# A change to a kernel

A Trainium2 kernel in raw Bass. Each change is traced through the code before it is run; then its result is given, and at the end why.

## The inputs

From the reference program:

~~~python
kernel_name = 'mk_xattn_ffn_d4_seqx_r8_7108c0'
~~~

The reference program's inputs, by name, type and shape:

~~~text
x: float32 [4, 512, 128]
ctx_1024: float32 [4, 77, 128]
mask_BxS2_bk0: bool [4, 77]
L0_xattn_Wq: float32 [128, 1024]
L0_xattn_Wk: float32 [128, 1024]
L0_xattn_Wv: float32 [128, 1024]
L0_xattn_Wo: float32 [1024, 128]
L0_xattn_bo: float32 [128]
L0_ffn_norm_weight: float32 [128]
L0_ffn_gate_weight: bfloat16 [8, 128]
L0_ffn_gate_bias: bfloat16 [8]
L0_ffn_mlp1_weight: bfloat16 [8, 256, 128]
L0_ffn_mlp1_bias: bfloat16 [8, 256]
L0_ffn_mlp2_weight: bfloat16 [8, 128, 128]
L0_ffn_mlp2_bias: bfloat16 [8, 128]
L1_xattn_wq_w: float32 [128, 128]
L1_xattn_wq_b: float32 [128]
L1_xattn_wk_w: float32 [128, 128]
L1_xattn_wk_b: float32 [128]
L1_xattn_wv_w: float32 [128, 128]
L1_xattn_wv_b: float32 [128]
L1_xattn_dense_w: float32 [128, 128]
L1_xattn_dense_b: float32 [128]
L1_ffn_Wr: float32 [128, 8]
L1_ffn_W1: float32 [8, 128, 512]
L1_ffn_W2: float32 [8, 512, 128]
L2_xattn_W: float32 [128, 256]
L2_xattn_b: float32 [128]
L2_ffn_W1: float32 [8, 128, 512]
L2_ffn_b1: float32 [8, 512]
L2_ffn_W2: float32 [8, 512, 128]
L2_ffn_b2: float32 [8, 128]
L3_xattn_W: float32 [128, 128]
L3_xattn_b: float32 [128]
L3_ffn_gate_w: float32 [8, 128]
L3_ffn_w1: float32 [8, 128, 128]
L3_ffn_w2: float32 [8, 128, 128]
L3_ffn_w3: float32 [8, 128, 128]
L3_ffn_w1s: float32 [1, 128, 128]
L3_ffn_w2s: float32 [1, 128, 128]
L3_ffn_w3s: float32 [1, 128, 128]
~~~

## The kernel

This version passes the check below. Parts that the changes do not touch are left out, as marked.

~~~python
import numpy as np
import concourse.bass as bass
from concourse import mybir
from contextlib import ExitStack
F32 = mybir.dt.float32
BF16 = mybir.dt.bfloat16
U8 = mybir.dt.uint8
U32 = mybir.dt.uint32
I32 = mybir.dt.int32
ALU = mybir.AluOpType
ACT = mybir.ActivationFunctionType
AXX = mybir.AxisListType.X
P = 128
B, SEQ, D = 4, 512, 128
G, J = B, SEQ // P
T = G * J
M = 77
H = 16
# ... lines 19 to 23 left out
E = 8
F = 512
FC = F // P
CAP = T * P // E
LN_EPS = 1e-5
# ... lines 29 to 37 stand in the diff
SIGNALS |= {k: [(s, G) for s in STAGES if s != "f2"] for k in ("xt", "xte")}
SIGNALS |= {k: [(s, 1) for s in STAGES] for k in ("ve", "rstd")}
SIGNALS |= {"nv": [(s, 2) for s in STAGES]}
SIGNALS |= {k: [(s, 3 * T) for s in HEADED] + [("a3", G)] for k in ("sc", "sub", "pt")}
SIGNALS |= {k: [(s, T) for s in HEADED] + [("a2", G), ("a3", G)] for k in ("out",)}
# ... lines 43 to 64 stand in the diff
class Steps:
    def __init__(self, eng, sem, base=0):
        self.eng, self.sem, self.base, self.n = eng, sem, base, 0
    def __call__(self, ins):
        self.n += 1
        ins.then_inc(self.sem, 1)
        self.eng.wait_ge(self.sem, self.base + self.n)
def build(nc, A, out):
    ctx = ExitStack()
    with ctx:
        def sb(name, shape, dt=F32):
            return ctx.enter_context(nc.sbuf_tensor(name, shape, dt))
        sems = {}
        def sem(name):
            stage, _, signal = name.partition("_")
            if stage in STAGES and signal in SIGNALS:
                name = signal
            if name not in sems:
                sems[name] = ctx.enter_context(nc.semaphore(name))
            return sems[name]
        def at(name, n):
            stage, _, signal = name.partition("_")
            base = 1 if name in FROM_ONE or (stage in STAGES and signal in FROM_ONE) else 0
            for s, count in SIGNALS.get(signal, ()) if stage in STAGES else ():
                if s == stage:
                    return sem(name), n + base
# ... lines 91 to 96 stand in the diff
        grpque = sb("grpque", [P, 2, J, P])
        grpT = grpque[:, 0, :, :]
        queT = grpque[:, 1, :, :]
        xc = grpque[:, :, :, :].rearrange("p a j n -> p (a j n)").bitcast(BF16).rearrange("p (t d) -> p t d", t=T)
        nrm = xnT[:, 0:2, :].rearrange("p a n -> p (a n)").bitcast(BF16).rearrange("p (t d) -> p t d", t=T)
        nT = xnT[:, 2:4, :].rearrange("p a n -> p (a n)").bitcast(BF16).rearrange("p (g n) -> p g n", g=G)
        ident = sb("ident", [P, P])
        identb = sb("identb", [P, P], BF16)
# ... lines 105 to 119 left out
        w13_l3 = R2[:, 0:9 * 256].rearrange("p (e n) -> p e n", e=9)
        w2_l3 = R2[:, 9 * 256:9 * 384].rearrange("p (e n) -> p e n", e=9)
# ... lines 122 to 130 left out
        prbf = prb[:, :, :].rearrange("p a n -> p (a n)")
        kvT1 = prbf[:, 0:2 * B * M].rearrange("p (a n) -> p a n", a=2)
        vblk = prbf[:, 640:640 + 2 * HM].rearrange("p (a n) -> p a n", a=2)
# ... lines 134 to 140 stand in the diff
        res1 = R2[:, 5504:5504 + T * D].rearrange("p (k n) -> p k n", k=T)
        srt2 = R3[:, 0:NBLK * D].rearrange("p (k n) -> p k n", k=NBLK)
        res2 = R3[:, NBLK * D:2 * NBLK * D].rearrange("p (k n) -> p k n", k=NBLK)
        srtT = prbf[:, 0:NBLK * P]
        hid1 = prbf[:, 2048:2048 + 2 * FC * 256].rearrange("p (a c n) -> p a c n", a=2, c=FC)
        hid2 = prbf[:, NBLK * P:NBLK * P + 2 * FC * P].rearrange("p (a c n) -> p a c n", a=2, c=FC)
        back = prbf[:, 0:T * D].rearrange("p (t n) -> p t n", t=T)
        mlpl = prT[:, 1, 0:2 * SEQ].rearrange("p (a n) -> p a n", a=2)
# ... lines 149 to 156 left out
        m1T = sb("m1T", [P, E * 2, P], BF16)
        m2r = prT[:, 0, 0:512].bitcast(BF16).rearrange("p (e n) -> p e n", e=E)
        m2T = sb("m2T", [P, E, P])
        wsel1 = m1T[:, :, :].rearrange("p a n -> p (a n)").bitcast(F32).rearrange("p (a n) -> p a n", a=2)
        wsel2 = m2T[:, :, :].rearrange("p (a c) n -> p a c n", a=2)
        b2pair = R2[:, 7552:7552 + E * D].rearrange("p (e n) -> p e n", e=E)
        m1br = sb("m1br", [E, 2 * P], BF16)
        m1bT = sb("m1bT", [P, 2, E])
        b1r = sb("b1r", [E * FC, P])
        b1T = sb("b1T", [P, E * FC])
        nwB = sb("nwB", [P, D])
# ... lines 168 to 176 left out
        onesb = sb("onesb", [P, P], BF16)
# ... lines 178 to 182 left out
        mean = sb("mean", [P, T])
        ve = sb("ve", [P, T])
        rstd = sb("rstd", [P, T])
        mx = sb("mx", [P, 2, H])
# ... lines 187 to 194 stand in the diff
        tA = sb("tA", [P, T, E])
        gs = sb("gs", [P, 12, T])
        gi = sb("gi", [P, T], I32)
        oh = sb("oh", [P, 2, T, E])
# ... lines 199 to 207 left out
        tab = sb("tab", [P, 2, NBLK])
        tabi = sb("tabi", [P, NBLK, 2], I32)
# ... lines 210 to 216 stand in the diff
        outs1 = nc.dram_tensor("outs1", [T * P, D], F32, kind="Internal").ap()
        rows2 = nc.dram_tensor("rows2", [NBLK * P, D], F32, kind="Internal").ap()
        outs2 = nc.dram_tensor("outs2", [NBLK * P, D], F32, kind="Internal").ap()
        vwd = nc.dram_tensor("vwd", [B, HM, D], F32, kind="Internal").ap()
        bank = [ctx.enter_context(nc.psum_tensor(f"bank{i}", [P, 512], F32)) for i in range(8)]
        def b4(i):
            return bank[i][:, :].rearrange("p (j n) -> p j n", j=4)
        def bb(i):
            return bank[i][:, :].bitcast(BF16).rearrange("p (j n) -> p j n", j=8)
# ... lines 226 to 239 left out
        def _(sp):
# ... lines 241 to 253 left out
            sp.dma_start(w3r[:, 0:2, :], A["L2_xattn_W"].rearrange("p (a n) -> p a n", a=2)).then_inc(sem("ld_w3"), 16)
            sp.dma_start(w3r[:, 2, :], A["L3_xattn_W"]).then_inc(sem("ld_w3"), 16)
            sp.dma_start(gw3r[:, :], A["L3_ffn_gate_w"]).then_inc(sem("ld_small"), 16)
# ... lines 257 to 264 stand in the diff
            sp.dma_start(gbB[:, :], A["L0_ffn_gate_bias"].rearrange("(a n) -> a n", a=1).partition_broadcast(P)
                         ).then_inc(sem("ld_later"), 16)
            sp.dma_start(maskw[:, :], A["mask_BxS2_bk0"].rearrange("(a n) -> a n", a=1).partition_broadcast(P)
                         ).then_inc(sem("ld_later"), 16)
# ... lines 269 to 306 left out
            def sorted_rows(name, n_it, rows, srt, res, outs, per):
                sp.wait_ge(*at(name + "_put", 16 * T))
# ... lines 309 to 323 stand in the diff
        @block.gpsimd
        def _(pool):
# ... lines 326 to 340 left out
            c(pool.affine_select(out=lower[:, :], in_=onesb[:, :], compare_op=ALU.is_gt, fill=0.0,
                                 base=0, pattern=[[1, P]], channel_multiplier=-1))
# ... lines 343 to 347 left out
            c(pool.tensor_copy(tok[:, :], i32[:, 0:T]))
# ... lines 349 to 356 stand in the diff
                pool.wait_ge(*at(name + "_ve", 1))
                pool.tensor_tensor(rstd[:, :], ve[:, :], nhalf[:, :], ALU.pow).then_inc(sem(name + "_rstd"), 1)
            def attention(name, bias):
                def scale(g, j):
# ... lines 361 to 386 left out
# ... lines 387 to 394 stand in the diff
            def dispatch(name, rows, outs):
                pool.wait_ge(*at(name + "_idx", 1))
                pool.wait_ge(*at("zeroed", 16 * NZERO))
                for t in range(T):
                    pool.indirect_dma_start(out=rows, out_offset=bass.IndirectOffsetOnAxis(ap=idx[:, 0, t:t + 1], axis=0),
                                            in_=xn[:, t, :], in_offset=None).then_inc(sem(name + "_put"), 16)
            def collect(name, n, outs):
                pool.wait_ge(*at(name + "_yst", 16 * n))
# ... lines 403 to 409 stand in the diff
            pool.tensor_copy(b2first[:, :], b2pair[:, 0, :]).then_inc(sem("b2p"), 1)
# ... lines 411 to 427 left out
        def _(pe):
# ... lines 429 to 437 left out
            def mm(o, l, r, start=True, stop=True):
                return pe.matmul(o, l, r, start=start, stop=stop)
# ... lines 440 to 590 left out
            for g in range(G):
                pe.wait_ge(*at("f0_xte", g + 1))
                for j in range(J):
# ... lines 594 to 624 stand in the diff
# ... lines 625 to 640 left out
                def up(i, a):
                    pe.wait_ge(*at("f1_w1", 2 * i + a + 1))
                    for q in range(2):
                        if later(i):
                            pe.wait_ge(*at("f1_h", 4 * i + 2 * a + q - 3))
                        for c in range(2):
                            r = mm(bank[2 * a + q][:, c * CAP:(c + 1) * CAP],
                                   wsel1[:, a, (2 * q + c) * P:(2 * q + c + 1) * P],
                                   srtT[:, 0:T * P].rearrange("p (u n) -> p u n", n=CAP)[:, 2 * i + a, :])
                        r.then_inc(sem("f1_up"), 1)
                def down(i, a, last=False):
                    pe.wait_ge(*at("f1_w2", 2 * i + a + 1))
                    pe.wait_ge(*at("f1_h", 4 * i + 2 * a + 2))
                    if later(i):
                        pe.wait_ge(*at("f1_y", 2 * i + a - 1))
                    for r in range(2):
                        for c in range(FC):
                            x = mm(b4(4 + a)[:, r, :], hid1[:, a, c, r * P:(r + 1) * P], wsel2[:, a, c, :],
                                   c == 0, c == FC - 1)
                    x.then_inc(sem("f1_dn"), 1)
# ... lines 661 to 669 left out
            def experts2():
                def up(k, a):
                    pe.wait_ge(*at("f2_w1", 2 * k + a + 1))
                    if later(k):
                        pe.wait_ge(*at("f2_h", 2 * k + a - 1))
                    for c in range(FC):
                        r = mm(b4(a)[:, c, :], wsel1[:, a, c * P:(c + 1) * P],
                               srtT[:, :].rearrange("p (k n) -> p k n", n=P)[:, k, :])
                    r.then_inc(sem("f2_up"), 1)
# ... lines 679 to 689 stand in the diff
                down(0, 0)
# ... lines 691 to 714 left out
            rank("f2")
# ... lines 716 to 722 stand in the diff
                pe.wait_ge(*at("a3_qe", g))
                mm(bank[6][:, :], w3T[:, 2, :], xnT[:, g, :]).then_inc(sem("a3_q"), 1)
# ... lines 725 to 742 left out
            for t in range(T):
                if t % J == 0:
# ... lines 745 to 790 stand in the diff
# ... lines 791 to 858 left out
            def group_buffer(name, g, used, n):
                act.wait_ge(*at(used, n))
                act.activation(grpT[:, :, :].rearrange("p j n -> p (j n)"), xnT[:, g, :], ACT.Copy
                               ).then_inc(sem(name + "_gt"), 1)
# ... lines 863 to 903 left out
            for g in range(G):
                act.wait_ge(*at("f0_xt", g + 1))
                act.activation(nT[:, g, :], bb(6 + g % 2)[:, 0:4, :].rearrange("p j n -> p (j n)"), ACT.Copy
# ... lines 907 to 919 stand in the diff
                act.activation(lg[:, :, :], lg[:, :, :], ACT.Exp).then_inc(sem(name + "_gexp"), 1)
# ... lines 921 to 959 left out
            with act.Fori(0, G) as g:
                act.wait_ge(*at("a3_q", g + 1))
                act.wait_ge(*at("a3_sc", g))
                act.activation(queT[:, :, :].rearrange("p j n -> p (j n)"), bank[6][:, :], ACT.Relu,
                               bias=cols[:, 3:4]).then_inc(sem("a3_qe"), 1)
# ... lines 965 to 968 left out
# ... lines 969 to 999 stand in the diff
                return ap.unsqueeze(ax).to_broadcast(shape)
            def one(ap, t):
                return ap.unsqueeze(2)[:, t, :]
            def copy_at(o, i):
                return dve.tensor_scalar(o, i, 1.0, None, ALU.mult)
# ... lines 1005 to 1028 left out
                              ).then_inc(sem("rowc"), 1)
# ... lines 1030 to 1036 stand in the diff
                    i.then_inc(sem(name + "_st"), 1)
# ... lines 1038 to 1052 left out
                elif name == "f2":
# ... lines 1054 to 1063 stand in the diff
                def soft(g, j, first):
# ... lines 1065 to 1111 left out
            dve.wait_ge(*at("ld_x", 16))
# ... lines 1113 to 1119 stand in the diff
                c(dve.tensor_tensor(tA[:, :, :], tA[:, :, :], bc3(iota[:, :], [P, T, E], 1), ALU.mult))
# ... lines 1121 to 1130 left out
            for t in range(T):
                i = dve.tensor_tensor_reduce(nrm[:, t, :], xc[:, t, :], xc[:, t, :], 1.0, 0.0,
                                             ALU.mult, ALU.add, gs[:, 4, t:t + 1])
# ... lines 1134 to 1143 stand in the diff
            c(dve.tensor_tensor(lgb[:, :, :], bank[5][:, 0:T * E].rearrange("p (t e) -> p t e", t=T),
                                bc3(gbB[:, :], [P, T, E], 1), ALU.add))
            dve.tensor_copy(lg[:, :, :], lgb[:, :, :]).then_inc(sem("f0_lge"), 1)
# ... lines 1147 to 1153 left out
            for a in range(2):
# ... lines 1155 to 1195 stand in the diff
                dve.tensor_copy(lg[:, :, :], bank[5][:, 0:T * E].rearrange("p (t e) -> p t e", t=T)
# ... lines 1197 to 1216 left out
                c(dve.tensor_copy(tA[:, :, :], bank[4][:, 0:T * E].rearrange("p (t e) -> p t e", t=T)))
# ... lines 1218 to 1231 stand in the diff
            top(c, lg[:, :, :], oh[:, 0, :, :], 2)
# ... lines 1233 to 1257 left out
            with dve.Fori(1, E // 2) as i:
                weights1(i, 0)
                result1(i - 1, 0)
                weights1(i, 1)
# ... lines 1262 to 1269 stand in the diff
                dve.tensor_tensor(grp(X[:, :, :], g), b4(g), grp(X[:, :, :], g), ALU.add).then_inc(sem("a2_x"), 1)
            norm("f2", lambda g: dve.wait_ge(*at("a2_x", g + 1)))
# ... lines 1272 to 1308 left out
            dve.tensor_copy(tabi[:, :, 1], tab[:, 1, :]).then_inc(sem("tabi"), 1)
            dve.wait_ge(*at("tabi", 1))
# ... lines 1311 to 1337 stand in the diff
                p3 = prb[:, 0, 0:J * M].rearrange("p (j m) -> p j m", j=J)
                c = Steps(dve, sem("a3_c"), 3 * g)
# ... lines 1340 to 1348 left out
                for j in range(J):
                    dve.scalar_tensor_tensor(X[:, J * g + j, :], b4(2)[:, j, :], gs[:, 2, j:j + 1],
                                             X[:, J * g + j, :], ALU.mult, ALU.add).then_inc(sem("a3_x"), 1)
            norm("f3", lambda g: dve.wait_ge(*at("a3_x", T)))
            c = Steps(dve, sem("f3_ch"))
# ... lines 1354 to 1381 stand in the diff
# ... lines 1382 to 1399 left out
~~~

## The check

Each version is built for the chip and then run in the instruction-level simulator with its race detector on. The run must end, and the outputs must be finite and agree with the reference within bounds. A version can fail by a data race, a semaphore race, a deadlock, NaN or inf, wrong values, a read of memory that it has not written, or a refusal by the build. The simulator fills memory that was never written with NaN and refuses most reads of bytes that still belong to an earlier tile. The race detector takes semaphore waits and drains, with what follows from them, as order. Queue order serves between TensorE's matmuls and transposes, except in the row-tile case below; on another engine it does not order a compute instruction's write after an earlier compute instruction's read, whatever the distance. It also counts as data races, when nothing orders them, two engines on one PSUM bank and 32-partition quadrant, reads included; two matmuls from different row tiles of one tiling mode into one bank and quadrant; and two Pool instructions in which different Q7 cores both read or both write the same 16 partitions, the cores being counted from each operand's start partition. A wait on an engine's compute instruction covers its earlier compute instructions. Most reads of SBUF or PSUM bytes last written under another tensor's name are refused, padding included.

## Change 1, to the kernel above

~~~diff
--- before.py
+++ after.py
@@ -29,9 +29,10 @@
 LIMIT, ALPHA = 7.0, 1.702
 MASKED = -1e30
 NZERO = T // 4 + 6
-NCONST = 20
+NCONST = 24
 NBLK = (T * P + E * (P - 1)) // P
-NU = 5 * J
+NU = G + E * G
+C3 = 3 * E
 STAGES = ["a0", "f0", "a1", "f1", "a2", "f2", "a3", "f3"]
 HEADED = ["a0", "a1"]
 SIGNALS = {k: [(s, G) for s in STAGES] for k in ("st", "ln")}
@@ -43,22 +44,23 @@
 SIGNALS |= {k: [(s, T) for s in HEADED] for k in ("sm", "rs", "p")}
 SIGNALS |= {"mx": [(s, 3 * T) for s in HEADED], "exp": [("a0", T), ("a1", T), ("a3", G)],
             "pte": [("a0", 4 * T), ("a1", 4 * T), ("a3", G)], "xb": [("a0", G), ("a1", G), ("a2", G)],
-            "x": [("a0", T), ("f0", G), ("a1", T), ("a2", G), ("a3", T), ("f3", T)],
+            "x": [("a0", T), ("f0", G), ("a1", T), ("a2", G), ("a3", T), ("f3", 2 * G)],
             "q": [("a1", G), ("a3", G)], "qe": [("a1", G), ("a3", G)],
             "lg": [("f0", 1), ("f1", 1), ("f3", 1)], "lge": [("f0", 1), ("f1", 1), ("f3", 1)],
             "gap": [("f0", 1), ("f1", 1), ("a3", G), ("f3", 1)], "gexp": [("f0", 1), ("f1", 1), ("f3", 1)],
-            "acc": [("f0", E * G)],
-            "dn": [("f0", E * G), ("f1", E), ("f2", 2 * NBLK), ("f3", NU * G)],
-            "up": [("f0", E * G), ("f1", 2 * E), ("f2", 2 * NBLK), ("f3", NU * G)],
+            "cs": [("f0", 1), ("f3", 1)], "ct": [("f0", 2), ("f3", 2)], "cte": [("f0", 2), ("f3", 2)],
+            "dn": [("f0", E * G), ("f1", E), ("f2", 2 * NBLK), ("f3", NU)],
+            "up": [("f0", E * G), ("f1", 2 * E), ("f2", 2 * NBLK), ("f3", NU)],
             "h": [("f1", 2 * E), ("f2", 2 * NBLK)]}
 SIGNALS |= {k: [("f1", E), ("f2", 2 * NBLK)] for k in ("w1", "w2")}
-SIGNALS |= {k: [("f1", E), ("f2", NBLK)] for k in ("y",)}
+SIGNALS |= {"y": [("f1", E), ("f2", 2 * NBLK)]}
 SIGNALS |= {k: [("f1", 16 * E), ("f2", 16 * NBLK)] for k in ("yst",)}
-SIGNALS |= {k: [("f1", 16 * T), ("f2", 16 * T)] for k in ("put", "got")}
+SIGNALS |= {k: [("f1", 16 * T), ("f2", 16 * T)] for k in ("put",)}
+SIGNALS |= {f"got{g}": [("f1", 16 * J), ("f2", 16 * J)] for g in range(G)}
 SIGNALS |= {"idx": [("f1", 1), ("f2", 1)], "rk": [("f1", 1), ("f2", 1)], "pre": [("f1", 1), ("f2", 1)],
             "bt": [("f1", 4), ("f2", 6)], "bte": [("f1", 4), ("f2", 6)], "xs": [("f1", 16), ("f2", 16)],
             "add": [("f1", G), ("f2", G)]}
-FROM_ONE = ["acc", "dn", "h", "f0_act", "f0_gb", "f0_lb", "f0_sg", "f0_gl", "f3_prod", "f3_hte", "f3_ht"]
+FROM_ONE = ["h"]
 HORD = [0, 2, 4, 6, 1, 3, 5, 7, 8, 10, 12, 14, 9, 11, 13, 15]
 def later(n):
     return not isinstance(n, int) or n > 0
@@ -91,6 +93,9 @@
                 base += count
             assert stage not in STAGES or signal not in SIGNALS, name
             return sem(name), n + base
+        def wait_for(eng, name, n):
+            if not isinstance(n, int) or n > 0:
+                eng.wait_ge(*at(name, n))
         X = sb("X", [P, T, D])
         xn = sb("xn", [P, T, D])
         xnT = sb("xnT", [P, G, SEQ])
@@ -134,7 +139,8 @@
         w3r = prbf[:, 3712:4096].rearrange("p (a n) -> p a n", a=3)
         zero = R1[:, B * HM:B * HM + F]
         csB = prbf[:, 3200:3200 + B * P].rearrange("p (b n) -> p b n", b=B)
-        acc = prbf[:, 0:T * D].rearrange("p (t n) -> p t n", t=T)
+        CT = prbf[0:C3, 0:T * P // 2].bitcast(BF16)
+        Csp = prbf[:, 1024:1024 + T * C3 // 2].bitcast(BF16).rearrange("p (t c) -> p t c", t=T)
         hid = prbf[:, 2048:2048 + 4 * SEQ].rearrange("p (a n) -> p a n", a=4)
         mlpg = prT[:, 0, 0:2 * SEQ].rearrange("p (a n) -> p a n", a=2)
         srt1 = R2[:, 3456:3456 + T * D].rearrange("p (k n) -> p k n", k=T)
@@ -187,8 +193,8 @@
         sm = sb("sm", [P, 2, H])
         rs = sb("rs", [P, 2, H])
         csum = sb("csum", [P, B])
-        C9 = sb("C9", [P, T, E + 1])
         C = sb("C", [P, T, E])
+        Cr = sb("Cr", [P, T, E])
         lg = sb("lg", [P, T, E])
         lg2 = sb("lg2", [P, T, E])
         lgb = sb("lgb", [P, T, E], BF16)
@@ -210,7 +216,8 @@
         idx = sb("idx", [P, 2, T], I32)
         tok = sb("tok", [P, T])
         accb = sb("accb", [P, J, D], BF16)
-        m2row = sb("m2row", [1, E, D], BF16)
+        m2row = sb("m2row", [C3, D], BF16)
+        sel = sb("sel", [C3, E, P], BF16)
         b2first = sb("b2first", [P, D])
         i32 = sb("i32", [P, 32], I32)
         rows1 = nc.dram_tensor("rows1", [2 * T * P, D], F32, kind="Internal").ap()
@@ -257,8 +264,8 @@
             sp.dma_start(b1r[:, :], A["L2_ffn_b1"].rearrange("e (c p) -> (e c) p", p=P)).then_inc(sem("ld_small"), 16)
             sp.dma_start(gw0r[:, :], A["L0_ffn_gate_weight"]).then_inc(sem("ld_small"), 16)
             sp.dma_start(m1br[:, :], A["L0_ffn_mlp1_bias"]).then_inc(sem("ld_small"), 16)
-            sp.dma_start(m2row[:, :, :], A["L0_ffn_mlp2_bias"].rearrange("(a e) d -> a e d", a=1)
-                         ).then_inc(sem("ld_later"), 16)
+            for a in range(3):
+                sp.dma_start(m2row[a * E:(a + 1) * E, :], A["L0_ffn_mlp2_bias"]).then_inc(sem("ld_later"), 16)
             sp.dma_start(wr1[:, :], A["L1_ffn_Wr"]).then_inc(sem("ld_later"), 16)
             sp.dma_start(nwB[:, :], A["L0_ffn_norm_weight"].rearrange("(a n) -> a n", a=1).partition_broadcast(P)
                          ).then_inc(sem("ld_later"), 16)
@@ -309,15 +316,16 @@
                 n = n_it * per
                 sp.dma_start(srt[:, :, :], rows[0:n * P, :].rearrange("(k p) d -> p k d", p=P)
                              ).then_inc(sem(name + "_xs"), 16)
+                y = 1 if name == "f1" else 2
                 with sp.Fori(0, n_it) as k:
-                    sp.wait_ge(*at(name + "_y", k + 1))
+                    sp.wait_ge(*at(name + "_y", y * k + y))
                     sp.dma_start(outs.rearrange("(k r p) d -> p k r d", p=P, r=per)[:, k, :, :],
                                  res.rearrange("p (k r) d -> p k r d", r=per)[:, k, :, :]
                                  ).then_inc(sem(name + "_yst"), 16)
             sorted_rows("f1", E, rows1, srt1, res1, outs1, 2)
             sorted_rows("f2", NBLK, rows2, srt2, res2, outs2, 1)
             with sp.Fori(0, G) as g:
-                sp.wait_ge(*at("f3_x", J * (g + 1)))
+                sp.wait_ge(*at("f3_x", G + g + 1))
                 sp.dma_start(out.rearrange("b (j p) d -> p b j d", p=P)[:, g, :, :], X[:, :, :].rearrange(
                     "p (b j) d -> p b j d", b=B)[:, g, :, :]).then_inc(sem("stored"), 16)
             sp.wait_ge(*at("stored", 16 * G))
@@ -349,8 +357,12 @@
             c(pool.memset(lowE[:, :, :], 1.0))
             c(pool.affine_select(out=lowE[:, :, :], in_=lowE[:, :, :], compare_op=ALU.is_gt, fill=0.0,
                                  base=0, pattern=[[1, E], [-1, E]], channel_multiplier=0))
+            c(pool.memset(sel[:, :, :], 0.0))
+            for a in range(3):
+                c(pool.affine_select(out=sel[:, :, :], in_=sel[:, :, :], compare_op=ALU.not_equal, fill=1.0,
+                                     base=-E * a, pattern=[[-1, E], [0, P]], channel_multiplier=1))
             c(pool.memset(pre[:, :, :, :], 0.0))
-            pool.wait_ge(*at("ld_later", 80))
+            pool.wait_ge(*at("ld_later", 112))
             c(pool.tensor_copy(maskf[:, :, :].rearrange("p b m -> p (b m)"), maskw[:, :].bitcast(U8)))
             assert c.n == NCONST
             def pow_rstd(name):
@@ -387,8 +399,8 @@
             with pool.Fori(0, G) as g:
                 for e in range(E):
                     n = E * g + e
-                    pool.wait_ge(*at("f0_gl", n + 1))
                     pool.wait_ge(*at("f0_sg", n + 1))
+                    pool.wait_ge(*at("f0_wl", n + 1))
                     pool.tensor_tensor(hid[:, e % 2, :], hid[:, e % 2, :], hid[:, 2 + e % 2, :],
                                        ALU.mult).then_inc(sem("f0_act"), 1)
             attention("a1", 1)
@@ -403,7 +415,7 @@
                 for t in range(T):
                     pool.indirect_dma_start(out=back[:, t, :], out_offset=None, in_=outs,
                                             in_offset=bass.IndirectOffsetOnAxis(ap=idx[:, 1, t:t + 1], axis=0)
-                                            ).then_inc(sem(name + "_got"), 16)
+                                            ).then_inc(sem(f"{name}_got{t // J}"), 16)
             pow_rstd("f1")
             dispatch("f1", rows1, outs1)
             pool.wait_ge(*at("ld_b2", 16))
@@ -594,31 +606,48 @@
                     i = mm(bank[5][:, (J * g + j) * E:(J * g + j + 1) * E], nT[:, g, j * P:(j + 1) * P], gw0T[:, :])
             i.then_inc(sem("f0_lg"), 1)
             pe.wait_ge(*at("f0_lge", 1))
+            def weight_rows(name):
+                pe.wait_ge(*at(name + "_cs", 1))
+                for a in range(2):
+                    for t in range(8):
+                        i = pe.transpose(bb(4 + a)[0:C3, t, :], Csp[:, 8 * a + t, :], identb[:, :])
+                    i.then_inc(sem(name + "_ct"), 1)
+                pe.wait_ge(*at(name + "_cte", 2))
+            def spread(k, g, e):
+                return mm(bank[k][:, :], sel[:, e, :], CT.rearrange("p (g n) -> p g n", g=G)[:, g, :])
+            weight_rows("f0")
+            def f0_up(g, e):
+                n = E * g + e
+                wait_for(pe, "f0_gv", n - 1)
+                mm(bank[e % 2][:, :], m1T[:, 2 * e, :], nT[:, g, :])
+                wait_for(pe, "f0_lv", n - 1)
+                wait_for(pe, "f0_wl", n - 1)
+                mm(bank[2 + e % 2][:, :], m1T[:, 2 * e + 1, :], nT[:, g, :])
+                spread(4 + e % 2, g, e).then_inc(sem("f0_up"), 1)
             def f0_down(g, e):
-                n = E * g + e
-                pe.wait_ge(*at("f0_act", n + 1))
-                if e >= 2:
-                    pe.wait_ge(*at("f0_acc", n - 1))
-                else:
-                    pe.wait_ge(*at("f0_acc", E * g))
+                if e == 0:
+                    wait_for(pe, "f0_ob", g)
+                pe.wait_ge(*at("f0_act", E * g + e + 1))
                 for j in range(J):
-                    mm(b4(4 + e % 2)[:, j, :], onesb[0:1, :], m2row[0:1, e, :], True, False)
-                    i = mm(b4(4 + e % 2)[:, j, :], hid[:, e % 2, j * P:(j + 1) * P], m2T[:, e, :], False, True)
+                    i = mm(b4(6)[:, j, :], hid[:, e % 2, j * P:(j + 1) * P], m2T[:, e, :], e == 0 and j == 0,
+                           e == E - 1 and j == J - 1)
                 i.then_inc(sem("f0_dn"), 1)
-            with pe.Fori(0, G) as g:
+                if e == 0:
+                    for j in range(J):
+                        mm(b4(6)[:, j, :], CT.rearrange("p (t n) -> p t n", t=T)[:, J * g + j, :], m2row[:, :],
+                           False, False)
+            def f0_group(g, first):
                 for e in range(E):
-                    n = E * g + e
+                    f0_up(g, e)
                     if e >= 2:
-                        pe.wait_ge(*at("f0_gb", n - 1))
-                        pe.wait_ge(*at("f0_lb", n - 1))
-                    else:
-                        pe.wait_ge(*at("f0_gb", E * g))
-                        pe.wait_ge(*at("f0_lb", E * g))
-                    mm(bank[e % 2][:, :], m1T[:, 2 * e, :], nT[:, g, :])
-                    mm(bank[2 + e % 2][:, :], m1T[:, 2 * e + 1, :], nT[:, g, :]).then_inc(sem("f0_up"), 1)
-                    if e:
-                        f0_down(g, e - 1)
-                f0_down(g, E - 1)
+                        f0_down(g, e - 2)
+                    elif not first:
+                        f0_down(g - 1, E - 2 + e)
+            f0_group(0, True)
+            with pe.Fori(1, G) as g:
+                f0_group(g, False)
+            f0_down(G - 1, E - 2)
+            f0_down(G - 1, E - 1)
             pe.wait_ge(*at("f0_x", G))
             attention("a1", keys1, vals1, True)
             pe.wait_ge(*at("a1_x", T))
@@ -679,11 +708,10 @@
                 def down(k, a):
                     pe.wait_ge(*at("f2_w2", 2 * k + a + 1))
                     pe.wait_ge(*at("f2_h", 2 * k + a + 1))
-                    if a == 0 and later(k):
-                        pe.wait_ge(*at("f2_y", k))
+                    if later(k):
+                        pe.wait_ge(*at("f2_y", 2 * k + a - 1))
                     for c in range(FC):
-                        x = mm(bank[4][:, 0:D], hid2[:, a, c, :], wsel2[:, a, c, :], a == 0 and c == 0,
-                               a == 1 and c == FC - 1)
+                        x = mm(bank[4 + a][:, 0:D], hid2[:, a, c, :], wsel2[:, a, c, :], c == 0, c == FC - 1)
                     x.then_inc(sem("f2_dn"), 1)
                 up(0, 0)
                 up(0, 1)
@@ -716,7 +744,7 @@
             turn_rows("f2", srt2, NBLK)
             pe.wait_ge(*at("f2_bte", 6))
             experts2()
-            pe.wait_ge(*at("f2_y", NBLK))
+            pe.wait_ge(*at("f2_y", 2 * NBLK))
             turn("a3")
             pe.wait_ge(*at("a3_xte", G))
             with pe.Fori(0, G) as g:
@@ -745,46 +773,52 @@
                     pe.wait_ge(*at("f3_xte", t // J + 1))
                 i = mm(bank[5][:, t * E:(t + 1) * E], xnT[:, t // J, (t % J) * P:(t % J + 1) * P], gw3T[:, :])
             i.then_inc(sem("f3_lg"), 1)
-            pe.wait_ge(*at("f3_lge", 1))
             pe.wait_ge(*at("ld_w_l3", 16 * 6))
-            with pe.Fori(0, G) as g:
-                pe.wait_ge(*at("f3_gt", g + 1))
-                def up(u):
-                    j, pr = u // 5, u % 5
-                    ne = 2 if pr < 4 else 1
-                    n = NU * g + u
-                    pe.wait_ge(*at("f3_prod", n - 1 if u >= 2 else NU * g))
-                    for a in range(ne):
-                        i = pe.matmul(bank[u % 2][:, a * 256:(a + 1) * 256], grpT[:, j, :],
-                                      w13_l3[:, 2 * pr + a, :], start=True, stop=True)
-                    i.then_inc(sem("f3_up"), 1)
-                def back(u):
-                    j, pr = u // 5, u % 5
-                    ne = 2 if pr < 4 else 1
-                    n = NU * g + u
-                    pe.wait_ge(*at("f3_prod", n + 1))
-                    pe.wait_ge(*at("f3_hte", n - 1 if u >= 2 else NU * g))
-                    for a in range(ne):
-                        i = pe.transpose(b4(2 + u % 2)[:, a, :], hid[:, u % 2, a * P:(a + 1) * P], ident[:, :])
-                    i.then_inc(sem("f3_ht"), 1)
-                def down(u):
-                    j, pr = u // 5, u % 5
-                    ne = 2 if pr < 4 else 1
-                    n = NU * g + u
-                    pe.wait_ge(*at("f3_hte", n + 1))
-                    if pr == 0:
-                        pe.wait_ge(*at("f3_x", J * g + j - 1 if j >= 2 else J * g))
-                    for a in range(ne):
-                        i = mm(bank[4 + j % 2][:, 0:D], hid[:, 2 + u % 2, a * P:(a + 1) * P],
-                               w2_l3[:, 2 * pr + a, :], pr == 0 and a == 0, pr == 4)
-                    i.then_inc(sem("f3_dn"), 1)
-                for u in range(NU + 2):
-                    if u < NU:
-                        up(u)
-                    if 1 <= u <= NU:
-                        back(u - 1)
-                    if u >= 2:
-                        down(u - 2)
+            def f3_up(n, s, e, g):
+                if e < E:
+                    pe.wait_ge(*at("f3_sx", n - G + 1))
+                    src = mlpl[:, s, :]
+                else:
+                    src = xnT[:, g, :]
+                wait_for(pe, "f3_silu", n - 1)
+                mm(bank[s][:, :], w13_l3[:, e, 0:P], src)
+                wait_for(pe, "f3_hd", n - 1)
+                mm(bank[2 + s][:, :], w13_l3[:, e, P:2 * P], src).then_inc(sem("f3_up"), 1)
+            def f3_down(n, s, e, g):
+                pe.wait_ge(*at("f3_hd", n + 1))
+                if e in (0, E):
+                    wait_for(pe, "f3_x", g + (G if e == 0 else 0))
+                for j in range(J):
+                    i = mm(b4(6)[:, j, :], hid[:, s, j * P:(j + 1) * P], w2_l3[:, e, :], e in (0, E) and j == 0,
+                           e >= E - 1 and j == J - 1)
+                i.then_inc(sem("f3_dn"), 1)
+            def f3_spread(n, s, e, g):
+                spread(4 + s, g, e).then_inc(sem("f3_bc"), 1)
+            for g in range(G):
+                f3_up(g, g % 2, E, g)
+                if g:
+                    f3_down(g - 1, (g - 1) % 2, E, g - 1)
+            weight_rows("f3")
+            f3_spread(G, 0, 0, 0)
+            f3_spread(G + 1, 1, 1, 0)
+            f3_down(G - 1, (G - 1) % 2, E, G - 1)
+            def f3_group(g, first, last):
+                n = G + E * g
+                for e in range(E):
+                    f3_up(n + e, e % 2, e, g)
+                    if e < E - 2:
+                        f3_spread(n + e + 2, e % 2, e + 2, g)
+                    elif not last:
+                        f3_spread(n + e + 2, e % 2, e + 2 - E, g + 1)
+                    if e:
+                        f3_down(n + e - 1, (e - 1) % 2, e - 1, g)
+                    elif not first:
+                        f3_down(n - 1, (E - 1) % 2, E - 1, g - 1)
+            f3_group(0, True, False)
+            with pe.Fori(1, G - 1) as g:
+                f3_group(g, False, False)
+            f3_group(G - 1, False, True)
+            f3_down(NU - 1, (E - 1) % 2, E - 1, G - 1)
         @block.scalar
         def _(act):
             job = [0]
@@ -907,13 +941,30 @@
                                ).then_inc(sem("f0_xte"), 1)
             act.wait_ge(*at("f0_gap", 1))
             act.activation(gs[:, 3, :], gs[:, 2, :], ACT.Exp).then_inc(sem("f0_gexp"), 1)
-            with act.Fori(0, G) as g:
+            def weight_rows(name):
+                for a in range(2):
+                    act.wait_ge(*at(name + "_ct", a + 1))
+                    act.activation(CT[:, 8 * P * a:8 * P * (a + 1)],
+                                   bb(4 + a)[0:C3, :, :].rearrange("p j n -> p (j n)"), ACT.Copy
+                                   ).then_inc(sem(name + "_cte"), 1)
+            weight_rows("f0")
+            def f0_unit(g, e):
+                n, s = E * g + e, e % 2
+                act.wait_ge(*at("f0_up", n + 1))
+                wait_for(act, "f0_sg", n - 1)
+                wait_for(act, "f0_gl", n - 1)
+                act.activation(mlpg[:, s, :], bank[s][:, :], ACT.Identity, bias=m1bT[:, 0, e:e + 1]
+                               ).then_inc(sem("f0_gv"), 1)
+                act.activation(mlpl[:, s, :], bank[2 + s][:, :], ACT.Identity, bias=m1bT[:, 1, e:e + 1]
+                               ).then_inc(sem("f0_lv"), 1)
+                act.wait_ge(*at("f0_gb", n + 1))
+                wait_for(act, "f0_act", n - 1)
+                act.activation(hid[:, 2 + s, :], mlpg[:, s, :], ACT.Sigmoid, scale=ALPHA).then_inc(sem("f0_sg"), 1)
+            for e in range(E):
+                f0_unit(0, e)
+            with act.Fori(1, G) as g:
                 for e in range(E):
-                    n = E * g + e
-                    act.wait_ge(*at("f0_gb", n + 1))
-                    act.wait_ge(*at("f0_act", n - 1 if e >= 2 else E * g))
-                    act.activation(hid[:, 2 + e % 2, :], mlpg[:, e % 2, :], ACT.Sigmoid, scale=ALPHA
-                                   ).then_inc(sem("f0_sg"), 1)
+                    f0_unit(g, e)
             attention("a1", True)
             def gates_exp(name):
                 act.wait_ge(*at(name + "_gap", 1))
@@ -969,31 +1020,18 @@
                 act.activation(prT[0:M, 0, 0:J * P], bank[1][0:M, :], ACT.Copy).then_inc(sem("a3_pte"), 1)
             turned("f3")
             gates_exp("f3")
-            act.wait_ge(*at("f3_c", 1))
-            act.wait_ge(*at("f3_xte", G))
+            def silu(n, s):
+                act.wait_ge(*at("f3_up", n + 1))
+                wait_for(act, "f3_hd", n - 1)
+                act.activation(mlpg[:, s, :], bank[s][:, :], ACT.Silu).then_inc(sem("f3_silu"), 1)
+            silu(0, 0)
+            silu(1, 1)
+            weight_rows("f3")
+            for g in range(2, G):
+                silu(g, g % 2)
             with act.Fori(0, G) as g:
-                group_buffer("f3", g, "f3_up", NU * g)
-                def silu(u):
-                    j, pr = u // 5, u % 5
-                    ne = 2 if pr < 4 else 1
-                    act.wait_ge(*at("f3_up", NU * g + u + 1))
-                    act.wait_ge(*at("f3_prod", NU * g + u - 1 if u >= 2 else NU * g))
-                    for a in range(ne):
-                        i = act.activation(mlpg[:, u % 2, a * P:(a + 1) * P], bank[u % 2][:, a * 256:a * 256 + P],
-                                           ACT.Silu, scale=C9[:, J * g + j, 2 * pr + a:2 * pr + a + 1])
-                    i.then_inc(sem("f3_silu"), 1)
-                def hte(u):
-                    j, pr = u // 5, u % 5
-                    ne = 2 if pr < 4 else 1
-                    act.wait_ge(*at("f3_ht", NU * g + u + 1))
-                    act.wait_ge(*at("f3_dn", NU * g + u - 1 if u >= 2 else NU * g))
-                    act.activation(hid[:, 2 + u % 2, 0:ne * P], bank[2 + u % 2][:, 0:ne * P], ACT.Copy
-                                   ).then_inc(sem("f3_hte"), 1)
-                for u in range(NU + 1):
-                    if u < NU:
-                        silu(u)
-                    if u:
-                        hte(u - 1)
+                for e in range(E):
+                    silu(G + E * g + e, e % 2)
         @block.vector
         def _(dve):
             def bc3(ap, shape, ax):
@@ -1030,7 +1068,7 @@
             dve.tensor_scalar(maskf[:, :, :], maskf[:, :, :], MASKED, None, ALU.mult).then_inc(sem("rowc"), 1)
             dve.wait_ge(*at("rowc", 2))
             def norm(name, wait_x):
-                with dve.Fori(0, G) as g:
+                for g in range(G):
                     wait_x(g)
                     for j in range(J):
                         i = dve.bn_stats(st[:, J * g + j, :], X[:, J * g + j, :])
@@ -1054,10 +1092,10 @@
                     dve.wait_ge(*at("a2_xt", G))
                 elif name != "a0":
                     dve.wait_ge(*at(name + "_xt", 0))
-                with dve.Fori(0, G) as g:
+                for g in range(G):
                     for j in range(J):
                         t = J * g + j
-                        i = dve.tensor_scalar(xn[:, t, :], X[:, t, :], one(mean[:, :], t), one(rstd[:, :], t),
+                        i = dve.tensor_scalar(xn[:, t, :], X[:, t, :], mean[:, t:t + 1], rstd[:, t:t + 1],
                                               ALU.subtract, ALU.mult)
                     i.then_inc(sem(name + "_ln"), 1)
             def attention(name, wait_x):
@@ -1113,7 +1151,7 @@
             attention("a0", lambda g: None)
             def grp(tile, g):
                 return tile.rearrange("p (g j) d -> p g (j d)", g=G)[:, g, :].rearrange("p (j d) -> p j d", j=J)
-            dve.wait_ge(*at("ld_later", 80))
+            dve.wait_ge(*at("ld_later", 112))
             def top(c, src, dst, m):
                 c(dve.tensor_reduce(gs[:, m, :], src, AXX, ALU.max))
                 c(dve.tensor_tensor(tA[:, :, :], src, bc3(gs[:, m, :], [P, T, E], 2), ALU.is_equal))
@@ -1134,10 +1172,10 @@
             c(i)
             dve.tensor_scalar(gs[:, 0, :], gs[:, 4, :], 1.0 / D, LN_EPS, ALU.mult, ALU.add).then_inc(sem("f0_ms"), 1)
             dve.wait_ge(*at("f0_rms", 1))
-            with dve.Fori(0, G) as g:
+            for g in range(G):
                 for j in range(J):
                     t = J * g + j
-                    i = dve.scalar_tensor_tensor(nrm[:, t, :], xc[:, t, :], one(gs[:, 1, :], t), nwB[:, :],
+                    i = dve.scalar_tensor_tensor(nrm[:, t, :], xc[:, t, :], gs[:, 1, t:t + 1], nwB[:, :],
                                                  ALU.mult, ALU.mult)
                 i.then_inc(sem("f0_nrm"), 1)
             dve.wait_ge(*at("f0_lg", 1))
@@ -1155,41 +1193,55 @@
                 i = dve.tensor_tensor(oh[:, a, :, :], oh[:, a, :, :], bc3(gs[:, 8 + a, :], [P, T, E], 2), ALU.mult)
             c(i)
             c(dve.tensor_tensor(C[:, :, :], oh[:, 0, :, :], oh[:, 1, :, :], ALU.add))
-            dve.memset(acc, 0.0).then_inc(sem("acc0"), 1)
-            dve.wait_ge(*at("acc0", 1))
-            def accumulate(name, g, e, n, dst, upto):
-                dve.wait_ge(*at(name + "_dn", upto))
-                dve.wait_ge(*at(name + "_acc", n))
-                for j in range(J):
-                    i = dve.scalar_tensor_tensor(dst[:, J * g + j, :], b4(4 + e % 2)[:, j, :], C[:, J * g + j, e:e + 1],
-                                                 dst[:, J * g + j, :], ALU.mult, ALU.add)
-                i.then_inc(sem(name + "_acc"), 1)
-            with dve.Fori(0, G) as g:
-                for e in range(E):
-                    n = E * g + e
-                    s = e % 2
-                    dve.wait_ge(*at("f0_up", n + 1))
-                    dve.wait_ge(*at("f0_sg", n - 1 if e >= 2 else E * g))
-                    dve.wait_ge(*at("f0_gl", n))
-                    dve.tensor_scalar(mlpg[:, s, :], bank[s][:, :], m1bT[:, 0, e:e + 1], LIMIT, ALU.add, ALU.min
-                                      ).then_inc(sem("f0_gb"), 1)
-                    dve.tensor_scalar(mlpl[:, s, :], bank[2 + s][:, :], m1bT[:, 1, e:e + 1], -LIMIT, ALU.add, ALU.max
-                                      ).then_inc(sem("f0_lb"), 1)
-                    dve.wait_ge(*at("f0_lb", n + 1))
-                    dve.tensor_scalar(mlpl[:, s, :], mlpl[:, s, :], LIMIT, 1.0, ALU.min, ALU.add
-                                      ).then_inc(sem("f0_l1"), 1)
-                    dve.wait_ge(*at("f0_l1", n + 1))
-                    dve.wait_ge(*at("f0_dn", n - 1 if e >= 2 else E * g))
-                    dve.tensor_tensor(hid[:, s, :], mlpl[:, s, :], mlpg[:, s, :], ALU.mult).then_inc(sem("f0_gl"), 1)
-                    if e:
-                        accumulate("f0", g, e - 1, n - 1, acc, n)
-                accumulate("f0", g, E - 1, E * g + E - 1, acc, E * g + E)
-                dve.wait_ge(*at("f0_acc", E * (g + 1)))
-                c = Steps(dve, sem("f0_fin"), 2 * g)
-                c(copy_at(accb[:, :, :], grp(acc, g)))
+            def split(name, c):
+                c(dve.tensor_copy(Csp[:, :, 0:E], C[:, :, :]))
+                c(dve.tensor_tensor(Cr[:, :, :], C[:, :, :], Csp[:, :, 0:E], ALU.subtract))
+                c(dve.tensor_copy(Csp[:, :, E:2 * E], Cr[:, :, :]))
+                c(dve.tensor_tensor(Cr[:, :, :], Cr[:, :, :], Csp[:, :, E:2 * E], ALU.subtract))
+                dve.tensor_copy(Csp[:, :, 2 * E:3 * E], Cr[:, :, :]).then_inc(sem(name + "_cs"), 1)
+            split("f0", c)
+            def f0_clamped(g, e):
+                n, s = E * g + e, e % 2
+                dve.wait_ge(*at("f0_gv", n + 1))
+                dve.tensor_scalar(mlpg[:, s, :], mlpg[:, s, :], LIMIT, None, ALU.min).then_inc(sem("f0_gb"), 1)
+                dve.wait_ge(*at("f0_lv", n + 1))
+                dve.tensor_scalar(mlpl[:, s, :], mlpl[:, s, :], -LIMIT, LIMIT, ALU.max, ALU.min
+                                  ).then_inc(sem("f0_lb"), 1)
+            def f0_product(g, e):
+                n, s = E * g + e, e % 2
+                dve.wait_ge(*at("f0_gb", n + 1))
+                dve.wait_ge(*at("f0_lb", n + 1))
+                wait_for(dve, "f0_dn", n - 1)
+                dve.scalar_tensor_tensor(hid[:, s, :], mlpl[:, s, :], 1.0, mlpg[:, s, :], ALU.add, ALU.mult
+                                         ).then_inc(sem("f0_gl"), 1)
+            def f0_weighted(g, e):
+                n, s = E * g + e, e % 2
+                dve.wait_ge(*at("f0_up", n + 1))
+                dve.wait_ge(*at("f0_gl", n + 1))
+                dve.tensor_tensor(hid[:, s, :], hid[:, s, :], bank[4 + s][:, :], ALU.mult).then_inc(sem("f0_wl"), 1)
+            def f0_sum(g):
+                dve.wait_ge(*at("f0_dn", E * (g + 1)))
+                c = Steps(dve, sem("f0_fin"), g)
+                dve.tensor_scalar(accb[:, :, :], b4(6), 1.0, None, ALU.mult).then_inc(sem("f0_ob"), 1)
+                dve.wait_ge(*at("f0_ob", g + 1))
                 c(dve.tensor_tensor(accb[:, :, :], accb[:, :, :], grp(xc[:, :, :], g), ALU.add))
                 dve.tensor_tensor(grp(X[:, :, :], g), accb[:, :, :], grp(X[:, :, :], g), ALU.add
                                   ).then_inc(sem("f0_x"), 1)
+            def f0_group(g, first):
+                for e in range(E):
+                    if e == 2 and not first:
+                        f0_sum(g - 1)
+                    f0_clamped(g, e)
+                    if e:
+                        f0_weighted(g, e - 1)
+                    elif not first:
+                        f0_weighted(g - 1, E - 1)
+                    f0_product(g, e)
+            f0_group(0, True)
+            with dve.Fori(1, G) as g:
+                f0_group(g, False)
+            f0_weighted(G - 1, E - 1)
+            f0_sum(G - 1)
             attention("a1", lambda g: dve.wait_ge(*at("f0_x", g + 1)))
             def gates(name, c):
                 dve.wait_ge(*at(name + "_lg", 1))
@@ -1218,14 +1270,13 @@
             def chosen(c, m):
                 c(dve.tensor_tensor(tA[:, :, :], tA[:, :, :], oh[:, 0, :, :], ALU.mult))
                 c(dve.tensor_reduce(gs[:, m, :], tA[:, :, :], AXX, ALU.add))
-            def summed(name, weight):
-                dve.wait_ge(*at(name + "_got", 16 * T))
-                with dve.Fori(0, G) as g:
-                    for j in range(J):
-                        t = J * g + j
-                        i = dve.scalar_tensor_tensor(X[:, t, :], back[:, t, :], weight(t), X[:, t, :],
-                                                     ALU.mult, ALU.add)
-                    i.then_inc(sem(name + "_add"), 1)
+            def summed(name, g, weight):
+                dve.wait_ge(*at(f"{name}_got{g}", 16 * J))
+                for j in range(J):
+                    t = J * g + j
+                    i = dve.scalar_tensor_tensor(X[:, t, :], back[:, t, :], weight(t), X[:, t, :], ALU.mult, ALU.add)
+                i.then_inc(sem(name + "_add"), 1)
+                dve.wait_ge(*at(name + "_add", g + 1))
             norm("f1", lambda g: dve.wait_ge(*at("a1_x", T)))
             c = Steps(dve, sem("f1_c"))
             gates("f1", c)
@@ -1262,8 +1313,7 @@
                 result1(i - 1, 1)
             result1(E // 2 - 1, 0)
             result1(E // 2 - 1, 1)
-            summed("f1", lambda t: one(gs[:, 9, :], t))
-            norm("a2", lambda g: dve.wait_ge(*at("f1_add", g + 1)))
+            norm("a2", lambda g: summed("f1", g, lambda t: gs[:, 9, t:t + 1]))
             for g in range(G):
                 dve.wait_ge(*at("a2_out", g + 1))
                 dve.wait_ge(*at("a2_xb", g + 1))
@@ -1311,27 +1361,36 @@
             dve.wait_ge(*at("ld_w1_l2", 16))
             dve.wait_ge(*at("ld_w2_l2", 16))
             dve.wait_ge(*at("b2p", E + 1))
-            def weights2(k, a):
+            def result2(k, a):
+                e = dve.value_load(tabi[0:1, k, 0:1], min_val=0, max_val=E - 1) if a == 0 else None
+                dve.wait_ge(*at("f2_dn", 2 * k + a + 1))
+                if a:
+                    dve.wait_ge(*at("f2_y", 2 * k + 1))
+                dve.tensor_tensor(res2[:, k, :], bank[4 + a][:, 0:D], b2pair[:, e, :] if a == 0 else res2[:, k, :],
+                                  ALU.add).then_inc(sem("f2_y"), 1)
+            def first2(k, a):
                 e = dve.value_load(tabi[0:1, k, a:a + 1], min_val=0, max_val=E - 1)
                 if later(k):
                     dve.wait_ge(*at("f2_up", 2 * k + a - 1))
                 copy_at(wsel1[:, a, :], w1_l2[:, e, :]).then_inc(sem("f2_w1"), 1)
+                return e
+            def second2(k, a, e):
                 if later(k):
                     dve.wait_ge(*at("f2_dn", 2 * k + a - 1))
                 copy_at(wsel2[:, a, :, :], w2_l2[:, e, :, :]).then_inc(sem("f2_w2"), 1)
-            def result2(k):
-                e = dve.value_load(tabi[0:1, k, 0:1], min_val=0, max_val=E - 1)
-                dve.wait_ge(*at("f2_dn", 2 * k + 2))
-                dve.tensor_tensor(res2[:, k, :], bank[4][:, 0:D], b2pair[:, e, :], ALU.add).then_inc(sem("f2_y"), 1)
-            weights2(0, 0)
-            weights2(0, 1)
+            def weights2(k, between):
+                e0 = first2(k, 0)
+                e1 = first2(k, 1)
+                second2(k, 0, e0)
+                between(0)
+                second2(k, 1, e1)
+                between(1)
+            weights2(0, lambda a: None)
             with dve.Fori(1, NBLK) as k:
-                weights2(k, 0)
-                result2(k - 1)
-                weights2(k, 1)
-            result2(NBLK - 1)
-            summed("f2", lambda t: 0.5)
-            norm("a3", lambda g: dve.wait_ge(*at("f2_add", g + 1)))
+                weights2(k, lambda a: result2(k - 1, a))
+            result2(NBLK - 1, 0)
+            result2(NBLK - 1, 1)
+            norm("a3", lambda g: summed("f2", g, lambda t: 0.5))
             with dve.Fori(0, G) as g:
                 dve.wait_ge(*at("a3_sc", g + 1))
                 dve.wait_ge(*at("a3_pt", g))
@@ -1354,28 +1413,46 @@
             gates("f3", c)
             top_two(c, lg[:, :, :], 2)
             c(dve.tensor_tensor(oh[:, 0, :, :], oh[:, 0, :, :], oh[:, 1, :, :], ALU.add))
-            dve.memset(C9[:, :, E:E + 1], 1.0)
-            dve.tensor_tensor(C9[:, :, 0:E], oh[:, 0, :, :], lg[:, :, :], ALU.mult).then_inc(sem("f3_c"), 1)
-            dve.wait_ge(*at("f3_c", 1))
-            with dve.Fori(0, G) as g:
-                for u in range(NU + 3):
-                    if u < NU:
-                        j, pr = u // 5, u % 5
-                        ne = 2 if pr < 4 else 1
-                        dve.wait_ge(*at("f3_silu", NU * g + u + 1))
-                        dve.wait_ge(*at("f3_ht", NU * g + u - 1 if u >= 2 else NU * g))
-                        for a in range(ne):
-                            i = dve.scalar_tensor_tensor(hid[:, u % 2, a * P:(a + 1) * P],
-                                                         bank[u % 2][:, a * 256 + P:(a + 1) * 256],
-                                                         C9[:, J * g + j, 2 * pr + a:2 * pr + a + 1],
-                                                         mlpg[:, u % 2, a * P:(a + 1) * P], ALU.mult, ALU.mult)
-                        i.then_inc(sem("f3_prod"), 1)
-                    if u >= 7 and (u - 7) % 5 == 0:
-                        j = (u - 7) // 5
-                        dve.wait_ge(*at("f3_dn", NU * g + 5 * (j + 1)))
-                        t = J * g + j
-                        dve.tensor_tensor(X[:, t, :], bank[4 + j % 2][:, 0:D], X[:, t, :], ALU.add
-                                          ).then_inc(sem("f3_x"), 1)
+            c(dve.tensor_tensor(C[:, :, :], oh[:, 0, :, :], lg[:, :, :], ALU.mult))
+            split("f3", c)
+            def f3_hidden(n, s):
+                dve.wait_ge(*at("f3_silu", n + 1))
+                wait_for(dve, "f3_dn", n - 1)
+                dve.tensor_tensor(hid[:, s, :], mlpg[:, s, :], bank[2 + s][:, :], ALU.mult
+                                  ).then_inc(sem("f3_hd"), 1)
+            def f3_sum(n, g, k):
+                dve.wait_ge(*at("f3_dn", n))
+                if k >= G or not isinstance(k, int):
+                    dve.wait_ge(*at("f3_x", G))
+                dve.tensor_tensor(grp(X[:, :, :], g), b4(6), grp(X[:, :, :], g), ALU.add
+                                  ).then_inc(sem("f3_x"), 1)
+            def f3_scaled(n, s, g):
+                dve.wait_ge(*at("f3_bc", n - G + 1))
+                wait_for(dve, "f3_up", n - 1)
+                dve.tensor_tensor(mlpl[:, s, :], xnT[:, g, :], bank[4 + s][:, :], ALU.mult
+                                  ).then_inc(sem("f3_sx"), 1)
+            for g in range(G):
+                f3_hidden(g, g % 2)
+                if g:
+                    f3_sum(g, g - 1, 0)
+            f3_scaled(G, 0, 0)
+            f3_scaled(G + 1, 1, 0)
+            f3_sum(G, G - 1, 0)
+            def f3_group(g, first, last):
+                n = G + E * g
+                for e in range(E):
+                    f3_hidden(n + e, e % 2)
+                    if e < E - 2:
+                        f3_scaled(n + e + 2, e % 2, g)
+                    elif not last:
+                        f3_scaled(n + e + 2, e % 2, g + 1)
+                    if e == 0 and not first:
+                        f3_sum(n, g - 1, G)
+            f3_group(0, True, False)
+            with dve.Fori(1, G - 1) as g:
+                f3_group(g, False, False)
+            f3_group(G - 1, False, True)
+            f3_sum(NU, G - 1, G)
 _INS = ['x', 'ctx_1024', 'mask_BxS2_bk0', 'L0_xattn_Wq', 'L0_xattn_Wk', 'L0_xattn_Wv', 'L0_xattn_Wo', 'L0_xattn_bo',
         'L0_ffn_norm_weight', 'L0_ffn_gate_weight', 'L0_ffn_gate_bias', 'L0_ffn_mlp1_weight', 'L0_ffn_mlp1_bias',
         'L0_ffn_mlp2_weight', 'L0_ffn_mlp2_bias', 'L1_xattn_wq_w', 'L1_xattn_wq_b', 'L1_xattn_wk_w', 'L1_xattn_wk_b',
~~~

### Trace

1. The hunks in diff order.
 - Constants and signal tables: NCONST 24, NU = G + E*G = 36, C3 = 24. New shared `cs`, `ct`, `cte`, `got{g}`; `y` for f2 becomes 2*NBLK; FROM_ONE keeps only `h`.
 - `wait_for` skips integer counts of 0 or less.
 - `CT` and `Csp` in prbf replace `acc`. `Cr` replaces `C9`. `m2row` becomes [24, D] and `sel` [24, E, P] is new.
 - SP: three m2row loads, `y*k+y` waits, store waits on `f3_x` at G+g+1.
 - Pool: `sel` constants, ld_later 112, `f0_act` waits on `f0_wl`, `got` split by group.
 - PE: f0 experts with `weight_rows`, `spread` and bank 6; f2 down into banks 4 and 5; f3 rewritten over banks 0-6.
 - ACT: `weight_rows`, `f0_unit`, `silu`.
 - DVE: unrolled norms, `split`, the f0 pipeline, per-group `summed`, f2 results per slot, the f3 pipeline.

2. Do the constants count? One memset and three affine_selects add 4, so 20 becomes 24. For `sel`, the value p - 8a - e is zero exactly at p = 8a + e, so row 8a+e of expert e is 1, and three selects give the three rows. ld_later: m2row x3, wr1, nwB, gbB and maskw are 7 loads, 112. Both printed waiters say 112.

3. Are the new names written before they are read? `Csp` is written by `split` up to `f0_cs`. PE waits on `f0_cs`, transposes 8+8 blocks into banks 4 and 5 (8 x 256 bytes = one bank), and ACT copies to `CT` after `f0_ct`. PE waits on `f0_cte` 2 before `spread`. `Csp` spans columns 1024 to 1216 and `CT` 0 to 1024, disjoint, both under prb. `sel` reaches PE through Pool's `f0_rms` work, DVE and `f0_cs`. m2row reaches it through DVE's 112 wait and `f0_cs`. Bank 5 held the logits, and `f0_lge` comes after their read.

4. The f0 pipeline, units n = 8g+e. `f0_up` n waits `gv`, `lv` and `wl` at n-1, which is unit n-2, the last user of the same slot. For n=0 and 1 it skips. ACT waits `sg` and `gl` at n-1 before rewriting mlpg and mlpl, and `f0_act` n-1 before rewriting hid[2+s]. DVE's product waits `dn` n-1 before hid[s]. Pool waits `sg` and `wl` n+1, then multiplies.
 Does it turn? At n=8 (g=1, e=0): PE up(8) needs wl 7, unit 6, weighted at DVE's trip 7. Then down(6) needs act(6), available. At n=9 down(7) needs wl(7), which DVE issues at e=0 of group 1. At e=2 DVE's `f0_sum(0)` waits dn 8, which PE has posted after up(9); then `f0_ob` 1 lets down(1,0) reuse bank 6. No cycle there.

5. Bank 6 in f0: `e == 0 and j == 0` starts once, clearing the whole bank's bits as the Trainium skill's PSUM page states, so columns j=1 to 3 overwrite and later matmuls add. The K=24 bias matmuls follow with start False. Sum and writer are separated by `dn` and `ob`. Next, accb is rewritten one group later: is the earlier read of accb ordered? The product's wait on `f0_gb`, a DVE increment issued after that read, covers it.

6. f2: `y` is posted twice per block, down(k,a) waits y at 2k+a-1, which is result(k-1,a). SP waits 2k+2. result2(k,1) waits 2k+1 before reading res2. The remainder of the PE loop in `experts2` is left out. `got` per group: 4 DMAs of 16 make 64, and `summed` waits 16*J. All agree.

7. f3 values. Shared units are n=0 to 3, experts n=4 to 35. Scaling xnT by the spread weight feeds both gate and up columns, matching the old scaling of silu's input and of the product. `f3_x` at g+G for e=0 counts 4 shared sums plus g groups. Counts: up 36, dn 36, x 8. These agree with the table.

8. f3 start-up, whether the engine orders mesh. PE:
 `for g in range(G): f3_up(g, g % 2, E, g); if g: f3_down(g - 1, ...)`, and after the loop `weight_rows("f3")`.
 So PE issues up0, up1, down0, up2, down1, up3, down2, and only then the transposes that post `f3_ct`.
 ACT: `silu(0, 0)`, `silu(1, 1)`, `weight_rows("f3")`, then `for g in range(2, G): silu(g, g % 2)`.
 DVE: `split("f3", c)`, then f3_hidden(0), f3_hidden(1), f3_sum(1, 0, 0), f3_hidden(2), and so on.

9. By hand. DVE posts `f3_cs`, so that is not the obstacle. up0 and up1 post up=2 (relative). silu(0) and silu(1) post silu=2. hidden(0) posts hd=1; PE's down0 passes, dn=1. up2 waits silu 1 and hd 1, passes. hidden(1) gives hd=2; down1 passes. f3_sum(1, 0, 0) gives x=1, which down1's `f3_x` wait of 1 needs; it passes, dn=2. up3 waits silu 2 and hd 2, passes. Now down2 waits `pe.wait_ge(*at("f3_hd", n + 1))` with n=2, hd >= 3.
 hd 3 comes from f3_hidden(2), which waits `f3_silu` 3. That is silu(2), placed on ACT after `weight_rows("f3")`.

10. Can ACT pass `weight_rows` earlier? Its first wait is `f3_ct` 1. `ct` is shared: f0 contributed exactly 2, so the base is 2 and the wait is for 3. Only PE's third `i.then_inc(sem(name + "_ct"), 1)` supplies it, and that stands behind down2 in PE's program. PE waits for DVE, DVE for ACT, ACT for PE. Each engine's wait blocks its own stream, and nothing else increments `ct`, `f3_silu` or `f3_hd`. The cycle holds on every schedule.

11. Remaining f3 loop, briefly. spread(n+e+2) into bank 4+s follows up(n+e), whose `f3_sx` wait shows scaled(n+e) has read that bank. The last group stops spreading at e=6. Nothing else disagrees, though it is not reached.

12. Weighing: f0, f1, f2 and the attention changes close on the printed lines. No race or illegal operand was found ahead of f3. The certain fault is the three-engine cycle at PE's down2, ACT's `f3_ct` wait and DVE's `f3_silu` wait. The forecast is that the run never ends, as a deadlock in f3's shared-expert phase.

Verdict before the run: it deadlocks (chance of passing: 3 in 100).

### Result

The version deadlocked.

~~~text
DeadlockException: Deadlock detected!
simulate(): machine quiescent with 7 timeline(s) still parked — deadlock:
  Core 0: ACT waits for PE, PE waits for DVE, DVE waits for ACT.
  The program has branches, so an instruction said to be still to come may never run.
  Core 0: ACT is stuck at I-4221 (Activation, kernel.py:947): ct (Sem163) is 2 and must be >= 3. PE I-2922 (Matmult, kernel.py:613) would add 1, but comes 12 instructions after I-2909, where PE is stuck; 1 more instruction would add to it.
  Core 0: PE is stuck at I-2909 (EventSemaphore, just before kernel.py:451): f3_hd (Sem179) is 2 and must be >= 3. DVE I-6163 (TensorTensor, kernel.py:1421) would add 1, but comes 1 instruction after I-6162, where DVE is stuck; 25 more instructions would add to it.
  Core 0: DVE is stuck at I-6162 (EventSemaphore, just before kernel.py:1421): f3_silu (Sem180) is 2 and must be >= 3. ACT I-4226 (Activation, kernel.py:1026) would add 1, but comes 3 instructions after I-4221, where ACT is stuck; 9 more instructions would add to it.
  Core 0: SP is stuck at I-6430 (FusedRegOps, just before kernel.py:329): x (Sem130) is 57 and must be >= 61. DVE I-6165 (TensorTensor, kernel.py:1427) would add 1, but comes 2 instructions after I-6162, where DVE is stuck; 5 more instructions would add to it.
  Core 0: PL is stuck at I-6423 (EventSemaphore, just after kernel.py:370): barrier_Pool_Activation_PE_DVE_SP_gather (Sem96) is 0 and must be >= 4. ACT I-6414 (Drain) would add 1, but comes 35 instructions after I-4221, where ACT is stuck; 3 more instructions would add to it.
~~~

## Trying a fix

Steps 9 and 10 found this cycle: PE stops at f3_hd 2 of 3, DVE at f3_silu 2 of 3, ACT at ct 2 of 3, in `weight_rows("f3")`. ACT must run units 2 and 3 first, matching PE's order.

~~~diff
--- before.py
+++ after.py
@@ -1027,7 +1027,7 @@
             silu(0, 0)
             silu(1, 1)
-            weight_rows("f3")
             for g in range(2, G):
                 silu(g, g % 2)
+            weight_rows("f3")
             with act.Fori(0, G) as g:
                 for e in range(E):
~~~

silu(2) needs up 3 and hd 1, both posted before the stop, so hidden(2) frees down2; silu(3) needs up 4 and hd 2, also available. PE then transposes, and ACT's copies free the spreads. In the expert loop each wait points to work issued earlier. No wait, count or buffer changes. What remains is a race or value fault in the f3 loop that the deadlock hid, or one resting on left-out lines. Chance of passing: 85 in 100.

The patched version passed the check.

The run confirms that moving ACT's copies behind `silu(2, 0)` and `silu(3, 1)` ends the cycle and that the expert loop behind it also passes; the patched version was not run on a chip. The patch cures the fault with no added wait. It gives up copying `CT` between the first two and the last two shared units. The other place is PE's shared loop, where the transposes and both spreads could follow `f3_up` of units 0 and 1.

## Why change 1 failed

The deciding rule comes from the code and the message: each engine takes its waits in program order, and here each increment still to come sits behind a wait that depends on it. Before the change ACT waited once for `f3_c`, set by DVE ahead of its own unit loop, and no transpose of the weights stood between the units. A chip would hang too: the Trainium skill's debugging page names an unsatisfiable set of semaphore waits as a cause (not run).

The trace in hindsight. Steps 8 to 10 decided it, and they hold: they wrote out the order of PE, ACT and DVE and closed the cycle. Recounted: `Csp` ends at 1024 + 192 = 1216; `ld_later` is 7 x 16 = 112; NU is 4 + 32 = 36.

Step 3 rests on the unprinted increment of `f0_rms`, and step 6 on left-out parts of `experts2`. Step 12's "close on the printed lines" is therefore a little wide. The failing run reached `f3`, and the patched version passes with the `f0` and `f2` lines unchanged, so the check settles those doubts.

To carry over. When a one-off block such as `weight_rows` is inserted into a pipeline that several engines share, list each engine's program order around it and confirm that no engine must finish later units before the block while another cannot start them until after it.
